# A change to a kernel

A Trainium2 kernel in raw Bass. Each change is traced through the code before it is run; then its result is given, and at the end why.

## The inputs

From the reference program:

~~~python
kernel_name = 'mk_gnn_preln_d4_gnn_r32_1d6e05'
~~~

The reference program's inputs, by name, type and shape:

~~~text
x: float32 [50000, 128]
src: int32 [25000]
dst: int32 [25000]
edge_type_16: int32 [25000]
L0_gnn_q_w0: float32 [128, 128]
L0_gnn_q_b0: float32 [128]
L0_gnn_k_w0: float32 [128, 128]
L0_gnn_k_b0: float32 [128]
L0_gnn_v_w0: float32 [128, 128]
L0_gnn_v_b0: float32 [128]
L0_gnn_s_w0: float32 [128, 128]
L0_gnn_s_b0: float32 [128]
L0_gnn_q_w1: float32 [128, 128]
L0_gnn_q_b1: float32 [128]
L0_gnn_k_w1: float32 [128, 128]
L0_gnn_k_b1: float32 [128]
L0_gnn_v_w1: float32 [128, 128]
L0_gnn_v_b1: float32 [128]
L0_gnn_s_w1: float32 [128, 128]
L0_gnn_s_b1: float32 [128]
L1_gnn_Wl0: float32 [128, 256]
L1_gnn_bl0: float32 [256]
L1_gnn_Wr0: float32 [128, 256]
L1_gnn_Wl1: float32 [256, 128]
L1_gnn_bl1: float32 [128]
L1_gnn_Wr1: float32 [256, 128]
L2_gnn_rates: float32 [16]
L2_gnn_W1: float32 [128, 128]
L2_gnn_b1: float32 [128]
L2_gnn_W2: float32 [256, 128]
L2_gnn_b2: float32 [128]
L2_gnn_e1_w: float32 [16, 64]
L2_gnn_e1_b: float32 [64]
L2_gnn_e2_w: float32 [64, 128]
L2_gnn_e2_b: float32 [128]
L3_gnn_bases: float32 [8, 128, 128]
L3_gnn_coefficients: float32 [16, 8]
L3_gnn_w_self: float32 [128, 128]
~~~

## The kernel

This version passes the check below. Parts that the changes do not touch are left out, as marked.

~~~python
from contextlib import ExitStack
import concourse.bass as bass
from concourse import mybir
F32 = mybir.dt.float32
I32 = mybir.dt.int32
ALU = mybir.AluOpType
ACT = mybir.ActivationFunctionType
N = 50000
E = 25000
D = 128
P = 128
T = 4
GROUP = T * P
CHAINS = 4
NG = -(-E // (CHAINS * GROUP)) * CHAINS
# ... lines 16 to 20 left out
HEADS = 4
REL = 16
BASES = 8
FAR = 1e30
# ... lines 25 to 30 left out
        self.sem, self.unit, self.per, self.primed = sem, unit, per * unit, per * unit if primed else 0
    def at(self, i, k=1):
        return self.sem, i * self.per + (self.primed - self.per + k * self.unit)
    def done(self, i):
        return self.sem, i * self.per + self.primed
    def before(self, i):
        assert self.primed > 0
        return self.sem, i * self.per + (self.primed - self.per)
class Phase:
    def __init__(self, nc, name, chains=CHAINS):
        self.nc, self.name, self.stack, self.sems, self.counts = nc, name, ExitStack(), [], []
        self.chains, self.turns = range(chains), NG // chains
        self.waits_stood = self.sem("waits_stood")
    def sb(self, name, shape, dtype=F32):
        return self.stack.enter_context(self.nc.sbuf_tensor(f"{self.name}_{name}", shape, dtype))
    def psum(self, name, shape):
        return self.stack.enter_context(self.nc.psum_tensor(f"{self.name}_{name}", shape, F32))
    def sbs(self, name, shape, dtype=F32):
        return [self.sb(f"{name}{u}", shape, dtype) for u in self.chains]
# ... lines 50 to 52 left out
    def down(self, i, u):
        return (NG + len(self.chains) - 1 - u) - len(self.chains) * i
# ... lines 55 to 60 left out
    def each(self, name, per=1, unit=1, primed=False, soft=False):
        all_chains = [Count(self.sem(f"{name}{u}"), per, unit, primed) for u in self.chains]
        if primed:
            self.counts += [(c, soft) for c in all_chains]
        return all_chains
    def walk(self, eng, steps, step):
        lag = [u * steps // len(self.chains) for u in self.chains]
        def turn(i, last, now):
            for k in range(1, steps + 1):
                for u in self.chains:
                    if k > lag[u] and now:
                        step(k - lag[u], i, u)
                    if k <= lag[u] and last:
                        step(k - lag[u] + steps, i - 1, u)
        turn(1, False, True)
# ... lines 76 to 81 stand in the diff
        for n, (c, by_gpsimd) in enumerate(self.counts):
            if by_gpsimd != soft:
                continue
            if c.unit == 16:
                eng.dma_start(cell[0:1, n:n + 1], anything[0:1, n:n + 1]).then_inc(c.sem, c.primed)
            else:
                eng.sem_inc(c.sem, c.primed)
# ... lines 89 to 92 left out
class Norm:
    def __init__(self, ph, per=1, name="norm"):
# ... lines 95 to 97 left out
        self.scale = ph.sbs(f"{name}_scale", [P, T])
        self.shift = ph.sbs(f"{name}_shift", [P, T])
        self.step = ph.each(f"{name}_step", per=6 * per)
        self.root = ph.each(f"{name}_root", per=per)
        self.out = ph.each(f"{name}_out", per=per)
    def vector_stats(self, dve, u, i, k, src, w=P):
        st, part, step = self.stats[u], self.part[u], self.step[u]
        for j in range(T):
            ins = dve.bn_stats(st[:w, j, :], src[:w, j, :])
# ... lines 107 to 122 left out
        step = self.step[u]
# ... lines 124 to 135 left out
def turn_to_features(pe, bank, tokens, ident, w=P):
    for j in range(T):
        ins = pe.transpose(bank[:, j, :w], tokens[:w, j, :], ident[:w, :w])
    return ins
def turn_to_tokens(pe, bank, features, ident, w=P):
    for j in range(T):
        ins = pe.transpose(bank[:w, j, :], features[:, j, :w], ident[:, :])
    return ins
def product_features(pe, bank, weight, features, start=True, stop=True, w=P):
    return pe.matmul(bank[:, :, :w], weight, features[:, :, :w], start=start, stop=stop)
def product_tokens(pe, bank, features, weight, w=P):
    for j in range(T):
        ins = pe.matmul(bank[:w, j, :], features[:, j, :w], weight, start=True, stop=True)
# ... lines 149 to 151 left out
        ins = pe.matmul(bank[:, t, :], tokens[:, t, :], same[:, 0, t, :], start=True, stop=True)
    return ins
def add_carry(dve, out, bank, same, carry, u, i):
    for n, t in enumerate(reversed(range(T))):
        if n:
            dve.wait_ge(*carry[u].at(i, n))
            col = out[u][:, t + 1, 0:1]
        elif u:
            dve.wait_ge(*carry[u - 1].done(i))
            col = out[u - 1][:, 0, 0:1]
        else:
            dve.wait_ge(*carry[-1].before(i))
            col = out[-1][:, 0, 0:1]
        dve.scalar_tensor_tensor(out=out[u][:, t, :], in0=same[:, 1, t, :], scalar=col,
                                 in1=bank[:, t, :], op0=ALU.mult, op1=ALU.add).then_inc(carry[u].sem, 1)
def last_of(signal, u, i):
    return signal[u - 1].done(i) if u else signal[-1].before(i)
def group_of(dram, g):
    return dram[bass.ds(g, 1)].rearrange("o p f -> (o p) f")
def table_rows(table, g):
    return table[bass.ds(g * GROUP, GROUP), :].rearrange("(p j) d -> p (j d)", j=T)
def flat(x):
    return x.rearrange("p j d -> p (j d)")
def load_weights(eng, sem, what):
    for to, of in what:
        eng.dma_start(to, of).then_inc(sem, 16)
    return 16 * len(what)
def column(vector):
    return vector.rearrange("(p o) -> p o", o=1)
# ... lines 181 to 187 stand in the diff
    col = ph.sbs("dst_col", [P, T], I32)
    rowf = ph.sbs("dst_rowf", [P, GROUP + 2])
    colf = ph.sbs("dst_colf", [P, T])
    same = ph.sbs("same", [P, 2, T, P])
# ... lines 192 to 200 stand in the diff
    slot_id = ph.sbs("slot_id", [P, T], I32)
    start_rows = ph.sb("start_rows", [N // 400, 400], I32)
    before = ph.sb("before", [P, P])
    spare = ph.sb("spare", [P, T], I32)
    source = ph.sbs("source", [P, GROUP], I32)
    source_col = ph.sbs("source_col", [P, T], I32)
# ... lines 207 to 212 left out
    add_row = ph.sbs("add_row", [P, T], I32)
    bank = ph.banks()
    source_in = ph.each("source_in", per=2, unit=16)
# ... lines 216 to 218 left out
    adds = ph.each("adds", per=2, primed=True)
    adds_out = ph.each("adds_out", unit=16, primed=True)
    spared = ph.each("spared")
    ones_in = ph.sem("ones_in")
# ... lines 223 to 234 stand in the diff
    puts = ph.each("puts", primed=True)
# ... lines 236 to 239 left out
    turns = ph.sem("scatter_turns")
    with nc.Block() as block:
        @block.sync
        def _(sp):
# ... lines 244 to 249 stand in the diff
                    g = ph.down(i, u)
                    sp.wait_ge(*rows_f[u].before(i))
                    ph.stand(sp)
                    sp.dma_start(row[u][:, :], over_partitions(s["dst_line"][bass.ds(g * GROUP, GROUP + 2)])
# ... lines 254 to 256 left out
                    ph.stand(sp)
                    sp.wait_ge(*slots_in[u].before(i))
                    ph.stand(sp)
# ... lines 260 to 262 left out
                    sp.wait_ge(*adds[u].before(i))
                    ph.stand(sp)
                    sp.dma_start(source[u][:, :], over_partitions(s["src_line"][bass.ds(g * GROUP, GROUP)])
                                 ).then_inc(source_in[u].sem, 16)
# ... lines 267 to 275 stand in the diff
                    act.activation(rowf[u][:, :], row[u][:, :], ACT.Copy).then_inc(rows_f[u].sem, 1)
                    act.wait_ge(*source_in[u].done(i))
# ... lines 278 to 313 stand in the diff
                                      one_col[:, 0:1], start=(a == 0), stop=False)
# ... lines 315 to 327 stand in the diff
                        line = rowf[u][:, 1 + t * P:1 + (t + 1) * P]
                        nxt = 1 + (t + 1) * P
# ... lines 330 to 348 stand in the diff
                                             ).then_inc(puts[u].sem, 1)
                    dve.wait_ge(*source_f[u].at(i))
                    dve.wait_ge(*repeats_mm[u].before(i))
                    for a in range(T):
                        ins = dve.tensor_scalar(equal[u][:, a, :], source[u][:, :], source_colf[u][:, a:a + 1],
                                                None, ALU.is_equal)
                    ins.then_inc(equal_made[u].sem, 1)
                    dve.wait_ge(*equal_made[u].at(i, 1))
                    for a in range(T):
# ... lines 358 to 388 stand in the diff
            pl.iota(start_rows[:, :], pattern=[[1, 400]], base=SLOTS, channel_multiplier=400
# ... lines 390 to 394 left out
            with pl.Fori(1, ph.turns + 1) as i:
                for u in ph.chains:
                    g = ph.down(i, u)
                    pl.wait_ge(*puts[u].at(i))
                    ph.stand(pl)
                    pl.dma_start(group_of(s["put_rows"], g), put[u][:, :]).then_inc(put_out[u].sem, 16)
# ... lines 401 to 410 left out
    ph = Phase(nc, "dense")
    cell = ph.sb("cell", [1, P])
    ident = ph.sb("ident", [P, P])
# ... lines 414 to 426 left out
    h_f = ph.sbs("h_f", [P, T, P])
# ... lines 428 to 430 left out
    bank = ph.banks()
# ... lines 432 to 438 left out
    turned = ph.each("turned", per=4)
# ... lines 440 to 443 left out
    x_ready = ph.each("x_ready", per=3)
# ... lines 445 to 452 left out
    idx = ph.sbs("idx", [P, 2, T], I32)
    found = ph.sbs("found", [P, 2, T], I32)
    ends = [[ph.sb(f"ends{u}{k}", [P, T, D]) for k in range(2)] for u in ph.chains]
    idx_in = ph.each("idx_in", unit=16)
# ... lines 457 to 476 left out
    def walk(eng, step):
        def turn(i, last, now, following):
            for k in range(1, STEPS + 1):
                for u in ph.chains:
                    if k > LAG[u] and u in now:
                        step(k - LAG[u], i, u, now[u], following.get(u))
                    if k <= LAG[u] and u in last:
                        step(k - LAG[u] + STEPS, i - 1, u, last[u], now.get(u))
        turn(1, {}, FULL, FULL)
        with eng.Fori(2, NODE_TURNS - 1) as i:
            turn(i, FULL, FULL, FULL)
        turn(NODE_TURNS - 1, FULL, FULL, LAST)
        turn(NODE_TURNS, FULL, LAST, {})
        turn(NODE_TURNS + 1, LAST, {}, {})
# ... lines 491 to 503 left out
            def step(k, i, u, wd, next_wd):
                if k == 4 and next_wd:
                    load_x(i + 1, u, next_wd)
                elif k == 6:
                    store(1, t1_ready[u].at(i), i, u, wd)
                elif k == 7:
                    store(2, norm.out[u].at(i, 2), i, u, wd)
                elif k == 9:
                    store(3, t3_ready[u].at(i), i, u, wd)
                elif k == 12:
                    store(4, t4_ready[u].at(i), i, u, wd)
                elif k == 13:
                    store(5, t5_ready[u].at(i), i, u, wd)
                elif k == 16:
                    store(7, out_ready[u].at(i), i, u, wd)
# ... lines 519 to 622 left out
            def add(to, a, b, wd):
                return dve.tensor_tensor(to[:wd, :, :], a, b, ALU.add)
# ... lines 625 to 710 left out
    def load(sp):
        load_weights(sp, rates_in, what)
        sp.wait_ge(rates_in, 16 * len(what))
        ph.stand(sp)
        sp.dma_start(ph_cell[:, :], w["ident"][0:1, 0:1]).then_inc(weights_in, 16)
# ... lines 716 to 723 left out
    def vector(dve, row, done, col=None):
# ... lines 725 to 737 left out
    return {"load": load, "tensor": tensor, "vector": vector}
def attend_edges(nc, w, s, level):
    first = level == 0
    ph = Phase(nc, f"logits{level}")
    cell = ph.sb("cell", [1, P])
    ident = ph.sb("ident", [P, P])
# ... lines 744 to 750 left out
    src_f, dst_f, x_f = (ph.sbs(n, [P, T, P]) for n in ("src_f", "dst_f", "x_f"))
    q_f, qk_f, value = (ph.sbs(n, [P, T, P]) for n in ("q_f", "qk_f", "value"))
    mask = ph.sbs("mask", [HEADS, 2, GROUP])
    logit = ph.sbs("logit", [HEADS, 2, GROUP])
    idx = ph.sbs("idx", [P, 2, T], I32)
    bank = ph.banks()
# ... lines 757 to 761 left out
    idx_in = ph.each("idx_in", unit=16)
    turned = ph.each("turned", per=3 if first else 2, primed=True)
# ... lines 764 to 884 left out
                        act.dma_start(group_of(s["h_f"], g), flat(dst_f[u][:, :, :])).then_inc(stored[u].sem, 16)
                        act.dma_start(group_of(s["x_f"], g), flat(x_f[u][:, :, :])).then_inc(stored[u].sem, 16)
# ... lines 887 to 936 left out
    ph = Phase(nc, f"softmax{level}")
    cell = ph.sb("cell", [1, P])
    ident, ws = ph.sb("ident", [P, P]), ph.sb("ws", [P, D])
# ... lines 940 to 943 left out
    h_f, x_f = ph.sbs("h_f", [P, T, P]), ph.sbs("x_f", [P, T, P])
    same = ph.sbs("same", [P, 2, T, P])
    mask = ph.sbs("mask", [HEADS, 2, GROUP])
# ... lines 947 to 950 left out
    guarded, inverse = (ph.sbs(n, [P, T, HEADS]) for n in ("guarded", "inverse"))
    inverse_row, skip, mean, mixed, g_f = (ph.sbs(n, [P, T, P]) for n in
                                           ("inverse_row", "skip", "mean", "mixed", "g_f"))
    row, h1_f = ph.sbs("row", [P, T, D]), ph.sbs("h1_f", [P, T, P])
    bank = ph.banks()
# ... lines 956 to 1002 left out
                                 group_of(s["same"], g)).then_inc(same_in[u].sem, 16)
# ... lines 1004 to 1006 left out
                        sp.dma_start(flat(x_f[u][:, :, :]), group_of(s["x_f"], g)).then_inc(x_in[u].sem, 16)
# ... lines 1008 to 1094 left out
                        act.dma_start(group_of(s["h_f"], g), flat(h1_f[u][:, :, :])).then_inc(stored[u].sem, 16)
# ... lines 1096 to 1162 left out
class Gather:
    def __init__(self, ph, s, level):
        self.ph, self.s, self.table = ph, s, s["table"][level]
        self.idx = ph.sbs("idx", [P, T], I32)
        self.rows = ph.sbs("rows", [P, T, D])
        self.same = ph.sbs("same", [P, 2, T, P])
        self.sums = ph.sbs("sums", [P, T, P])
        self.idx_in = ph.each("idx_in", unit=16)
# ... lines 1171 to 1173 left out
        self.carry = ph.each("carry", per=T, primed=True)
        self.zeros_set = ph.sem("sums_zero")
    def load(self, sp, u, i):
        sp.wait_ge(*self.rows_in[u].before(i))
        self.ph.stand(sp)
        sp.dma_start(self.idx[u][:, :], group_of(self.s["end_rows"], self.ph.down(i, u))[:, 0:T]
                     ).then_inc(self.idx_in[u].sem, 16)
        sp.wait_ge(*self.carry[u].before(i))
        self.ph.stand(sp)
        sp.dma_start(self.same[u][:, :, :, :].rearrange("p a j d -> p (a j d)"),
                     group_of(self.s["same"], self.ph.down(i, u))).then_inc(self.same_in[u].sem, 16)
    def gather(self, pl, u, i):
        pl.wait_ge(*self.idx_in[u].at(i))
        pl.wait_ge(*self.mm[u].before(i))
        self.ph.stand(pl)
        for t in range(T):
            pl.indirect_dma_start(self.rows[u][:, t, :], None, self.table,
                                  bass.IndirectOffsetOnAxis(ap=self.idx[u][:, t:t + 1], axis=0)
                                  ).then_inc(self.rows_in[u].sem, 16)
    def multiply(self, pe, u, i, bank):
        pe.wait_ge(*self.same_in[u].at(i))
        pe.wait_ge(*self.rows_in[u].done(i))
        sum_over_runs(pe, bank, self.rows[u], self.same[u]).then_inc(self.mm[u].sem, 1)
    def zero(self, dve):
        dve.memset(self.sums[-1][:, :, :], 0.0).then_inc(self.zeros_set, 1)
        dve.wait_ge(self.zeros_set, 1)
    def collect(self, dve, u, i, bank):
# ... lines 1201 to 1207 stand in the diff
    cell = ph.sb("cell", [1, P])
# ... lines 1209 to 1211 left out
    h_f, x_f, rate = (ph.sbs(n, [P, T, P]) for n in ("h_f", "x_f", "rate"))
    mean, next_x, row = (ph.sbs(n, [P, T, P]) for n in ("mean", "next_x", "row"))
    g3_f = [[ph.sb(f"g3_f{u}{k}", [P, T, P]) for k in range(2)] for u in ph.chains]
    bank = ph.banks()
    ga = Gather(ph, s, 2)
# ... lines 1217 to 1221 left out
    x_ready, row_ready = ph.each("x_ready", primed=True), ph.each("row_ready", primed=True)
# ... lines 1223 to 1241 left out
                    sp.dma_start(flat(h_f[u][:, :, :]), group_of(s["h_f"], g)).then_inc(h_in[u].sem, 16)
# ... lines 1243 to 1245 left out
                    sp.dma_start(flat(x_f[u][:, :, :]), group_of(s["x1_f"], g)).then_inc(x_in[u].sem, 16)
# ... lines 1247 to 1296 left out
                    act.dma_start(group_of(s["x_f"], g), flat(next_x[u][:, :, :])).then_inc(stored[u].sem, 16)
# ... lines 1298 to 1304 left out
            def step(k, i, u):
                if k == 2:
                    ga.collect(dve, u, i, bank[u][0])
                    dve.wait_ge(*ga.carry[u].done(i))
                    dve.wait_ge(*x_in[u].done(i))
                    dve.tensor_tensor(mean[u][:, :, :], ga.sums[u][:, :, :], rate[u][:, :, :], ALU.mult
                                      ).then_inc(mean_ready[u].sem, 1)
                elif k == 4:
                    dve.wait_ge(*skip_mm[u].at(i))
                    dve.wait_ge(*stored[u].before(i))
                    dve.scalar_tensor_tensor(out=flat(next_x[u][:, :, :]), in0=flat(bank[u][0][:, :, :]),
                                             scalar=b_l1[:, :], in1=flat(x_f[u][:, :, :]), op0=ALU.add,
                                             op1=ALU.add).then_inc(x_ready[u].sem, 1)
# ... lines 1318 to 1320 left out
    ph = Phase(nc, "sage1")
    cell = ph.sb("cell", [1, P])
    ident, w1, eps = ph.sb("ident", [P, P]), ph.sb("w1", [P, D]), ph.sb("eps", [P, 1])
    x_f, rate, root = (ph.sbs(n, [P, T, P]) for n in ("x_f", "rate", "root"))
    mean, next_x, h, h_f, scaled, row = (ph.sbs(n, [P, T, P]) for n in
                                         ("mean", "next_x", "h", "h_f", "scaled", "row"))
    bank = ph.banks()
    ga = Gather(ph, s, 3)
# ... lines 1329 to 1331 left out
    mean_ready, x_ready = ph.each("mean_ready"), ph.each("x_ready", primed=True)
    turned, h_ready = ph.each("turned", per=3), ph.each("h_ready")
# ... lines 1334 to 1350 left out
                    sp.dma_start(flat(x_f[u][:, :, :]), group_of(s["x_f"], g)).then_inc(x_in[u].sem, 16)
# ... lines 1352 to 1384 left out
            def step(k, i, u):
                if k == 3:
                    norm.scalar_root(act, u, i, 0, eps)
                elif k == 4:
                    norm.scalar_apply(act, u, i, 0, h[u], bank[u][1])
                elif k == 7:
                    g = ph.down(i, u)
                    act.wait_ge(*turned[u].at(i, 3))
                    act.wait_ge(*stored[u].before(i))
                    act.activation(flat(row[u][:, :, :]), flat(bank[u][0][:, :, :]), ACT.Copy
                                   ).then_inc(row_ready[u].sem, 1)
                    act.dma_start(group_of(s["x1_f"], g), flat(next_x[u][:, :, :])).then_inc(stored[u].sem, 16)
                    act.dma_start(group_of(s["g_f"], g), flat(scaled[u][:, :, :])).then_inc(stored[u].sem, 16)
                    act.wait_ge(*row_ready[u].at(i))
                    act.dma_start(table_rows(s["table"][4], g), flat(row[u][:, :, :])).then_inc(stored[u].sem, 16)
# ... lines 1400 to 1433 left out
    ph = Phase(nc, "gcn0")
    cell = ph.sb("cell", [1, P])
    ident, w2 = ph.sb("ident", [P, P]), ph.sb("w2", [P, D])
    b_1, rate_col = ph.sb("b_1", [P, 1]), ph.sb("rate_col", [P, 1])
    own, root = ph.sbs("own", [P, T, P]), ph.sbs("root", [P, T, P])
    both, mean, g_f, scaled, row = (ph.sbs(n, [P, T, P]) for n in ("both", "mean", "g_f", "scaled", "row"))
    bank = ph.banks()
    ga = Gather(ph, s, 4)
    weights_in, rate_steps, rates_set = ph.sem("weights_in"), ph.sem("rate_steps"), ph.sem("rates_set")
    own_in = ph.each("own_in", per=2, unit=16)
    both_ready, mean_ready, g_ready = ph.each("both_ready"), ph.each("mean_ready"), ph.each("g_ready")
    w2_mm, scaled_ready = ph.each("w2_mm"), ph.each("scaled_ready", primed=True)
    turned, row_ready = ph.each("turned"), ph.each("row_ready", primed=True)
# ... lines 1447 to 1475 left out
            def step(k, i, u):
                if k == 1:
                    pe.wait_ge(*row_ready[u].before(i))
                    ga.multiply(pe, u, i, bank[u][0])
                elif k == 2:
                    pe.wait_ge(*g_ready[u].at(i))
                    product_features(pe, bank[u][1], w2[:, :], g_f[u]).then_inc(w2_mm[u].sem, 1)
                elif k == 3:
                    pe.wait_ge(*scaled_ready[u].at(i))
                    turn_to_tokens(pe, bank[u][0], scaled[u], ident).then_inc(turned[u].sem, 1)
# ... lines 1486 to 1489 left out
            def step(k, i, u):
                if k == 2:
                    act.wait_ge(*mean_ready[u].at(i))
                    act.activation(flat(g_f[u][:, :, :]), flat(mean[u][:, :, :]), ACT.Relu, bias=b_1[:, :]
                                   ).then_inc(g_ready[u].sem, 1)
                elif k == 4:
                    g = ph.down(i, u)
                    act.wait_ge(*turned[u].at(i))
                    act.wait_ge(*stored[u].before(i))
                    act.activation(flat(row[u][:, :, :]), flat(bank[u][0][:, :, :]), ACT.Copy
                                   ).then_inc(row_ready[u].sem, 1)
                    act.dma_start(group_of(s["h_f"], g), flat(scaled[u][:, :, :])).then_inc(stored[u].sem, 16)
                    act.wait_ge(*row_ready[u].at(i))
                    act.dma_start(table_rows(s["table"][5], g), flat(row[u][:, :, :])).then_inc(stored[u].sem, 16)
# ... lines 1504 to 1530 left out
def gcn_out(nc, out, w, s):
    ph = Phase(nc, "gcn1")
    cell = ph.sb("cell", [1, P])
    ident, b_2, eps = ph.sb("ident", [P, P]), ph.sb("b_2", [P, 1]), ph.sb("eps", [P, 1])
    w_self = ph.sb("w_self", [P, D])
    own, root, x_f = (ph.sbs(n, [P, T, P]) for n in ("own", "root", "x_f"))
    both, mean, next_x, row, h_f = (ph.sbs(n, [P, T, P]) for n in ("both", "mean", "next_x", "row", "h_f"))
    last, out_row = ph.sbs("last", [P, T, P]), ph.sbs("out_row", [P, T, D])
    put = ph.sbs("put", [P, T], I32)
    bank = ph.banks()
    ga = Gather(ph, s, 5)
    norm = Norm(ph)
    weights_in, eps_set = ph.sem("weights_in"), ph.sem("eps_set")
    own_in, put_in = ph.each("own_in", per=3, unit=16), ph.each("put_in", unit=16)
    both_ready, mean_ready = ph.each("both_ready"), ph.each("mean_ready")
    x_ready = ph.each("x_ready", primed=True)
    turned, h_ready = ph.each("turned", per=3), ph.each("h_ready")
# ... lines 1548 to 1550 left out
    scattered = ph.each("scattered", per=T, unit=16, primed=True, soft=True)
    WHAT = [(ident[:, :], w["ident"]), (b_2[:, :], column(w["b2"])), (w_self[:, :], w["w_self"])]
    loaded = 16 * len(WHAT)
    with nc.Block() as block:
        @block.sync
# ... lines 1556 to 1573 stand in the diff
            def scatter(i, u):
                pl.wait_ge(*put_in[u].at(i))
                pl.wait_ge(*out_ready[u].at(i))
                ph.stand(pl)
                for t in range(T):
# ... lines 1579 to 1592 stand in the diff
        def _(pe):
            pe.wait_ge(weights_in, loaded)
            def step(k, i, u):
                if k == 1:
                    pe.wait_ge(*out_ready[u].before(i))
                    ga.multiply(pe, u, i, bank[u][0])
                elif k == 3:
                    pe.wait_ge(*x_ready[u].at(i))
                    turn_to_tokens(pe, bank[u][1], next_x[u], ident).then_inc(turned[u].sem, 1)
                elif k == 5:
                    pe.wait_ge(*norm.out[u].at(i))
                    turn_to_features(pe, bank[u][0], row[u], ident).then_inc(turned[u].sem, 1)
                elif k == 6:
                    pe.wait_ge(*h_ready[u].at(i))
                    product_features(pe, bank[u][1], w_self[:, :], h_f[u]).then_inc(self_mm[u].sem, 1)
                elif k == 7:
                    pe.wait_ge(*last_ready[u].at(i))
                    turn_to_tokens(pe, bank[u][0], last[u], ident).then_inc(turned[u].sem, 1)
# ... lines 1611 to 1667 left out
def relations(nc, out, w, s):
    ph = Phase(nc, "relational")
# ... lines 1670 to 1676 left out
    kind, one_hot = ph.sbs("kind", [REL, GROUP], I32), ph.sbs("one_hot", [REL, GROUP])
    source, source_col = ph.sbs("source", [P, GROUP], I32), ph.sbs("source_col", [P, T], I32)
# ... lines 1679 to 1681 left out
    add_row = ph.sbs("add_row", [P, T], I32)
# ... lines 1683 to 1686 left out
    kind_in, source_in = ph.each("kind_in", unit=16), ph.each("source_in", per=2, unit=16)
    idx_in, add_row_in = ph.each("idx_in", unit=16), ph.each("add_row_in", unit=16)
    rows_in = ph.each("rows_in", per=T, unit=16, soft=True)
    hot_ready = ph.each("hot_ready", primed=True)
    source_f, equal_ready = ph.each("source_f"), ph.each("equal_ready", primed=True)
    coef_mm, coef_ready = ph.each("coef_mm"), ph.each("coef_ready")
    turned, row_ready = ph.each("turned", primed=True), ph.each("row_ready")
# ... lines 1694 to 1696 left out
    added = ph.each("added", per=T, unit=16, primed=True, soft=True)
# ... lines 1698 to 1701 left out
    with nc.Block() as block:
        @block.sync
# ... lines 1704 to 1727 stand in the diff
            pl.iota(number[:, :], pattern=[[0, 1]], base=0, channel_multiplier=1).then_inc(number_set, 1)
            def gather(i, u):
                pl.wait_ge(*idx_in[u].at(i))
                pl.wait_ge(*turned[u].before(i))
                ph.stand(pl)
                for t in range(T):
                    pl.indirect_dma_start(rows[u][:, t, :], None, s["table"][6],
                                          bass.IndirectOffsetOnAxis(ap=idx[u][:, t:t + 1], axis=0)
                                          ).then_inc(rows_in[u].sem, 16)
            def add(i, u):
                pl.wait_ge(*add_row_in[u].at(i))
                pl.wait_ge(*total_ready[u].at(i))
                pl.wait_ge(*last_of(added, u, i))
                ph.stand(pl)
                for t in range(T):
# ... lines 1743 to 1756 stand in the diff
        def _(pe):
            pe.wait_ge(weights_in, loaded)
            def step(k, i, u):
                if k == 1:
                    pe.wait_ge(*rows_in[u].done(i))
                    pe.wait_ge(*total_ready[u].before(i))
                    turn_to_features(pe, turn_bank[u], rows[u], ident).then_inc(turned[u].sem, 1)
                    pe.wait_ge(*hot_ready[u].at(i))
                    pe.wait_ge(*weighted[u].before(i))
                    for t in range(T):
                        ins = pe.matmul(coef_bank[u][:, t, 0:BASES], one_hot[u][:, t * P:(t + 1) * P],
                                        table[:, :], start=True, stop=True)
                    ins.then_inc(coef_mm[u].sem, 1)
                elif k <= 1 + T:
                    t = k - 2
                    for half in range(2):
                        if t == 0:
                            pe.wait_ge(*(coef_ready if half else row_ready)[u].at(i))
                        else:
                            pe.wait_ge(*weighted[u].at(i, (t - 1) * BASES + 4 * (half + 1)))
                        ins = pe.matmul(based[u][:, 4 * half:4 * half + 4, :], row_f[u][:, t, :],
# ... lines 1778 to 1882 left out
def kernel(**inputs):
# ... lines 1884 to 1891 left out
    def scratch(name, shape, dtype=F32):
        return nc.dram_tensor(name, shape, dtype, kind="Internal").ap()
    s = {k: w[k] for k in ("dst_line", "dst_cols", "dst_around", "edge_ends", "slot_rows", "edge_type", "src_line",
                           "src_cols")}
    s["table"] = {n: scratch(f"table{n}", (ROWS if n < 6 else SLOTS, D)) for n in range(1, 7)}
    s["row_of_node"] = scratch("row_of_node", (N, 1), I32)
    s["put_rows"] = scratch("put_rows", (NG, P, T), I32)
    s["add_rows"] = scratch("add_rows", (NG, P, T), I32)
    s["end_rows"] = scratch("end_rows", (NG, P, 2 * T), I32)
# ... lines 1901 to 1907 stand in the diff
    gnn(nc, w["x"], out, w, s)
    r = run_bass_kernel_spmd(nc, [{f"in_{k}": a for k, a in arrays.items()}], core_ids=[0])
    return r.results[0]["out_x"][:N]
~~~

## The check

Each version is built for the chip and then run in the instruction-level simulator with its race detector on. The run must end, and the outputs must be finite and agree with the reference within bounds. A version can fail by a data race, a semaphore race, a deadlock, NaN or inf, wrong values, a read of memory that it has not written, or a refusal by the build. The simulator fills memory that was never written with NaN and refuses most reads of bytes that still belong to an earlier tile.

## Change 1, to the kernel above

~~~diff
--- before.py
+++ after.py
@@ -76,6 +76,24 @@
         with eng.Fori(2, self.turns + 1) as i:
             turn(i, True, True)
         turn(self.turns + 1, True, False)
+    def ahead_and_behind(self, eng, early, late):
+        half = len(self.chains) // 2
+        def turn(i, last, following):
+            for u in self.chains:
+                if following:
+                    early(i + 1, u)
+                if u >= half:
+                    late(i, u - half)
+                elif last:
+                    late(i - 1, u + half)
+        for u in self.chains:
+            early(1, u)
+        turn(1, False, True)
+        with eng.Fori(2, self.turns) as i:
+            turn(i, True, True)
+        turn(self.turns, True, False)
+        for u in range(half):
+            late(self.turns, u + half)
     def stand(self, eng):
         eng.sem_inc(self.waits_stood, 1)
     def prime(self, eng, cell, anything, soft=False):
@@ -181,7 +199,7 @@
 def over_partitions(vector, n=P):
     return vector.partition_broadcast(n)
 def edge_structure(nc, w, s):
-    ph = Phase(nc, "edges", 2)
+    ph = Phase(nc, "edges")
     cell = ph.sb("cell", [1, P])
     one_col = ph.sb("ones", [P, P])
     row = ph.sbs("dst_row", [P, GROUP + 2], I32)
@@ -192,9 +210,10 @@
     mask = ph.sbs("mask", [HEADS, 2, GROUP])
     differ = ph.sbs("differ", [HEADS, 2, GROUP])
     deg = ph.sbs("deg", [P, T, P])
-    rec = ph.sbs("rec", [1, 2, GROUP])
-    clip = ph.sbs("clip", [1, GROUP])
-    root = ph.sbs("root", [1, GROUP])
+    ident = ph.sb("ident", [P, P])
+    clip_root = ph.sbs("clip_root", [P, 2, T])
+    inverse = ph.sbs("inverse", [P, 2, T])
+    deg_row = ph.sbs("deg_row", [2 * T, P])
     around = ph.sbs("around", [P, 3, T], I32)
     put = ph.sbs("put", [P, T], I32)
     hit = ph.sbs("hit", [P, T])
@@ -223,12 +242,14 @@
     row_in = ph.each("row_in", per=2, unit=16)
     rows_f = ph.each("rows_f", primed=True)
     same_made = ph.each("same_made", primed=True)
-    mask_made = ph.each("mask_made", per=2)
+    mask_made = ph.each("mask_made", primed=True)
     deg_mm = ph.each("deg_mm")
     carry = ph.each("deg_carry", per=T, primed=True)
     clipped = ph.each("clipped")
     rooted = ph.each("rooted")
-    degs = ph.each("degs")
+    deg_turned = ph.each("deg_turned", per=2)
+    inverted = ph.each("inverted")
+    degs = ph.each("degs", primed=True)
     same_out = ph.each("same_out", per=3, unit=16, primed=True)
     around_in = ph.each("around_in", per=2, unit=16)
     hits = ph.each("hits")
@@ -244,6 +265,7 @@
             ph.prime(sp, cell, w["ident"])
             sp.dma_start(one_col[:, :], w["ones"]).then_inc(ones_in, 16)
             sp.dma_start(before[:, :], w["before"]).then_inc(ones_in, 16)
+            sp.dma_start(ident[:, :], w["ident"]).then_inc(ones_in, 16)
             sp.dma_start(spare[:, :], w["spare_rows"]).then_inc(ones_in, 16)
             with sp.Fori(1, ph.turns + 1) as i:
                 for u in ph.chains:
@@ -267,9 +289,9 @@
                     sp.dma_start(source_col[u][:, :], group_of(s["src_cols"], g)).then_inc(source_in[u].sem, 16)
         @block.scalar
         def _(act):
-            act.wait_ge(ones_in, 48)
-            with act.Fori(1, ph.turns + 1) as i:
-                for u in ph.chains:
+            act.wait_ge(ones_in, 64)
+            def step(k, i, u):
+                if k == 1:
                     act.wait_ge(*row_in[u].done(i))
                     act.wait_ge(*same_made[u].before(i))
                     act.activation(colf[u][:, :], col[u][:, :], ACT.Copy)
@@ -278,36 +300,48 @@
                     act.wait_ge(*equal_made[u].before(i))
                     act.activation(source_colf[u][:, :], source_col[u][:, :], ACT.Copy
                                    ).then_inc(source_f[u].sem, 1)
-                for u in ph.chains:
+                elif k == 2:
+                    act.wait_ge(*same_made[u].at(i))
+                    act.wait_ge(*same_out[u].before(i))
+                    act.activation(mask[u][:, :, :].rearrange("p a d -> p (a d)"),
+                                   differ[u][:, :, :].rearrange("p a d -> p (a d)"), ACT.Copy, scale=-FAR
+                                   ).then_inc(mask_made[u].sem, 1)
+                elif k == 5:
                     act.wait_ge(*clipped[u].at(i))
-                    act.activation(root[u][:, :], deg[u][0:1, :, :].rearrange("p j d -> p (j d)"), ACT.Sqrt,
-                                   bias=one_col[0:1, 0:1]).then_inc(rooted[u].sem, 1)
-                for u in ph.chains:
+                    act.activation(clip_root[u][:, 1, :], bank[u][0][:, :, 0], ACT.Sqrt,
+                                   bias=one_col[:, 0:1]).then_inc(rooted[u].sem, 1)
+                elif k == 7:
+                    act.wait_ge(*deg_turned[u].at(i, 2))
+                    act.wait_ge(*same_out[u].before(i))
+                    act.activation(deg_row[u][:, :], bank[u][0][0:2 * T, 0, :], ACT.Copy
+                                   ).then_inc(degs[u].sem, 1)
+                elif k == 8:
                     g = ph.down(i, u)
-                    act.wait_ge(*same_made[u].at(i))
                     act.dma_start(group_of(s["same"], g), same[u][:, :, :, :].rearrange("p a j d -> p (a j d)")
                                   ).then_inc(same_out[u].sem, 16)
-                    act.wait_ge(*mask_made[u].at(i, 2))
+                    act.wait_ge(*mask_made[u].at(i))
                     act.dma_start(group_of(s["masks"], g), mask[u][:, :, :].rearrange("p a d -> p (a d)")
                                   ).then_inc(same_out[u].sem, 16)
                     act.wait_ge(*degs[u].at(i))
-                    act.dma_start(group_of(s["degrees"], g), rec[u][:, :, :].rearrange("p a d -> p (a d)")
-                                  ).then_inc(same_out[u].sem, 16)
+                    act.dma_start(group_of(s["degrees"], g), deg_row[u][:, :]).then_inc(same_out[u].sem, 16)
                     act.wait_ge(*adds[u].done(i))
                     act.dma_start(group_of(s["add_rows"], g), add_row[u][:, :]).then_inc(adds_out[u].sem, 16)
+            ph.walk(act, 8, step)
             for u in ph.chains:
                 act.wait_ge(*same_out[u].done(ph.turns))
                 act.wait_ge(*adds_out[u].done(ph.turns))
         @block.tensor
         def _(pe):
-            pe.wait_ge(ones_in, 48)
-            with pe.Fori(1, ph.turns + 1) as i:
-                for u in ph.chains:
+            pe.wait_ge(ones_in, 64)
+            def step(k, i, u):
+                if k == 2:
                     pe.wait_ge(*same_made[u].at(i))
+                    pe.wait_ge(*degs[u].before(i))
                     product_features(pe, bank[u][0], one_col[:, :], same[u][:, 0, :, :]
                                      ).then_inc(deg_mm[u].sem, 1)
-                for u in ph.chains:
+                elif k == 3:
                     pe.wait_ge(*equal_made[u].done(i))
+                    pe.wait_ge(*adds[u].before(i))
                     for t in range(T):
                         for a in range(t):
                             pe.matmul(bank[u][1][:, t, 0:1], equal[u][:, a, t * P:(t + 1) * P],
@@ -315,13 +349,24 @@
                         ins = pe.matmul(bank[u][1][:, t, 0:1], equal_before[u][:, t, :], one_col[:, 0:1],
                                         start=(t == 0), stop=True)
                     ins.then_inc(repeats_mm[u].sem, 1)
+                elif k == 4:
+                    pe.wait_ge(*carry[u].done(i))
+                    for t in range(T):
+                        ins = pe.matmul(bank[u][0][:, t, 0:1], deg[u][:, t, :], ident[:, 0:1], start=True,
+                                        stop=True)
+                    ins.then_inc(deg_turned[u].sem, 1)
+                elif k == 6:
+                    pe.wait_ge(*inverted[u].at(i))
+                    pe.transpose(bank[u][0][0:2 * T, 0, :], inverse[u][:, :, :].rearrange("p a j -> p (a j)"),
+                                 ident[:, :]).then_inc(deg_turned[u].sem, 1)
+            ph.walk(pe, 8, step)
         @block.vector
         def _(dve):
             dve.memset(deg[-1][:, :, :], 0.0).then_inc(rows_made, 1)
             dve.wait_ge(rows_made, 1)
-            dve.wait_ge(ones_in, 48)
-            with dve.Fori(1, ph.turns + 1) as i:
-                for u in ph.chains:
+            dve.wait_ge(ones_in, 64)
+            def step(k, i, u):
+                if k == 1:
                     dve.wait_ge(*rows_f[u].at(i))
                     dve.wait_ge(*same_out[u].before(i))
                     for t in range(T):
@@ -330,19 +375,16 @@
                         dve.tensor_scalar(same[u][:, 0, t, :], line, colf[u][:, t:t + 1], None, ALU.is_equal)
                         dve.tensor_scalar(same[u][:, 1, t, :], line, rowf[u][:, nxt:nxt + 1], None,
                                           ALU.is_equal)
+                    dve.wait_ge(*mask_made[u].before(i))
                     at = rowf[u][0:HEADS, 1:GROUP + 1]
                     dve.tensor_tensor(differ[u][:, 0, :], at, rowf[u][0:HEADS, 0:GROUP], ALU.not_equal)
                     dve.tensor_tensor(differ[u][:, 1, :], at, rowf[u][0:HEADS, 2:GROUP + 2],
                                       ALU.not_equal).then_inc(same_made[u].sem, 1)
-                    dve.wait_ge(*same_made[u].at(i))
-                    dve.tensor_scalar(mask[u][:, 0, :], differ[u][:, 0, :], -FAR, None, ALU.mult
-                                      ).then_inc(mask_made[u].sem, 1)
-                    dve.tensor_scalar(mask[u][:, 1, :], differ[u][:, 1, :], -FAR, None, ALU.mult
-                                      ).then_inc(mask_made[u].sem, 1)
                     dve.wait_ge(*around_in[u].done(i))
                     dve.wait_ge(*put_out[u].before(i))
                     dve.tensor_tensor(hit[u][:, :], around[u][:, 0, :], around[u][:, 1, :],
                                       ALU.is_equal).then_inc(hits[u].sem, 1)
+                elif k == 2:
                     dve.wait_ge(*hits[u].at(i))
                     dve.scalar_tensor_tensor(out=put[u][:, :], in0=hit[u][:, :], scalar=NO_ROW,
                                              in1=around[u][:, 0, :], op0=ALU.mult, op1=ALU.add
@@ -358,31 +400,29 @@
                         ins = dve.tensor_tensor(equal_before[u][:, a, :], equal[u][:, a, a * P:(a + 1) * P],
                                                 before[:, :], ALU.mult)
                     ins.then_inc(equal_made[u].sem, 1)
-                for u in ph.chains:
+                elif k == 3:
+                    dve.wait_ge(*deg_mm[u].at(i))
+                    add_carry(dve, deg, bank[u][0], same[u], carry, u, i)
+                elif k == 4:
                     dve.wait_ge(*repeats_mm[u].at(i))
                     dve.wait_ge(*adds_out[u].before(i))
                     dve.tensor_scalar(repeated[u][:, :], bank[u][1][:, :, 0], 0.0, None, ALU.is_gt)
                     dve.tensor_tensor(to_spare[u][:, :], spare[:, :], source_col[u][:, :], ALU.subtract
                                       ).then_inc(adds[u].sem, 1)
-                for u in ph.chains:
-                    dve.wait_ge(*deg_mm[u].at(i))
-                    add_carry(dve, deg, bank[u][0], same[u], carry, u, i)
-                    dve.wait_ge(*carry[u].done(i))
-                    dve.tensor_scalar(clip[u][:, :], deg[u][0:1, :, :].rearrange("p j d -> p (j d)"), 1.0,
-                                      None, ALU.max).then_inc(clipped[u].sem, 1)
-                for u in ph.chains:
-                    dve.wait_ge(*clipped[u].at(i))
-                    dve.reciprocal(rec[u][:, 0, :], clip[u][:, :])
-                    dve.wait_ge(*rooted[u].at(i))
-                    dve.reciprocal(rec[u][:, 1, :], root[u][:, :]).then_inc(degs[u].sem, 1)
-                for u in ph.chains:
+                elif k == 5:
+                    dve.wait_ge(*deg_turned[u].at(i, 1))
+                    dve.tensor_scalar(clip_root[u][:, 0, :], bank[u][0][:, :, 0], 1.0, None, ALU.max
+                                      ).then_inc(clipped[u].sem, 1)
                     dve.wait_ge(*adds[u].at(i, 1))
                     dve.tensor_tensor(offset[u][:, :], repeated[u][:, :], to_spare[u][:, :],
                                       ALU.mult).then_inc(spared[u].sem, 1)
-                for u in ph.chains:
+                elif k == 6:
+                    dve.wait_ge(*rooted[u].at(i))
+                    dve.reciprocal(inverse[u][:, :, :], clip_root[u][:, :, :]).then_inc(inverted[u].sem, 1)
                     dve.wait_ge(*spared[u].at(i))
                     dve.tensor_tensor(add_row[u][:, :], offset[u][:, :], source_col[u][:, :],
                                       ALU.add).then_inc(adds[u].sem, 1)
+            ph.walk(dve, 8, step)
         @block.gpsimd
         def _(pl):
             ph.prime(pl, cell, w["ident"], soft=True)
@@ -1201,7 +1241,7 @@
         dve.wait_ge(*self.mm[u].at(i))
         add_carry(dve, self.sums, bank, self.same[u], self.carry, u, i)
 def degree_row(s, g, which, n=P):
-    row = s["degrees"][bass.ds(g, 1)].rearrange("o p f -> (o p f)")[which * GROUP:(which + 1) * GROUP]
+    row = s["degrees"][bass.ds(g, 1), which * T:(which + 1) * T].rearrange("o p f -> (o p f)")
     return over_partitions(row, n)
 def sage_hidden(nc, w, s):
     ph = Phase(nc, "sage0")
@@ -1556,18 +1596,19 @@
         def _(sp):
             ph.prime(sp, cell, w["ident"])
             load_weights(sp, weights_in, WHAT)
-            with sp.Fori(1, ph.turns + 1) as i:
-                for u in ph.chains:
-                    g = ph.down(i, u)
-                    ga.load(sp, u, i)
-                    sp.wait_ge(*x_ready[u].before(i))
-                    ph.stand(sp)
-                    sp.dma_start(flat(own[u][:, :, :]), group_of(s["h_f"], g)).then_inc(own_in[u].sem, 16)
-                    sp.dma_start(flat(root[u][:, :, :]), degree_row(s, g, 1)).then_inc(own_in[u].sem, 16)
-                    sp.dma_start(flat(x_f[u][:, :, :]), group_of(s["x1_f"], g)).then_inc(own_in[u].sem, 16)
-                    sp.wait_ge(*scattered[u].before(i))
-                    ph.stand(sp)
-                    sp.dma_start(put[u][:, :], group_of(s["put_rows"], g)).then_inc(put_in[u].sem, 16)
+            def load(i, u):
+                g = ph.down(i, u)
+                ga.load(sp, u, i)
+                sp.wait_ge(*x_ready[u].before(i))
+                ph.stand(sp)
+                sp.dma_start(flat(own[u][:, :, :]), group_of(s["h_f"], g)).then_inc(own_in[u].sem, 16)
+                sp.dma_start(flat(root[u][:, :, :]), degree_row(s, g, 1)).then_inc(own_in[u].sem, 16)
+                sp.dma_start(flat(x_f[u][:, :, :]), group_of(s["x1_f"], g)).then_inc(own_in[u].sem, 16)
+            def load_put(i, u):
+                sp.wait_ge(*scattered[u].before(i))
+                ph.stand(sp)
+                sp.dma_start(put[u][:, :], group_of(s["put_rows"], ph.down(i, u))).then_inc(put_in[u].sem, 16)
+            ph.ahead_and_behind(sp, load, load_put)
         @block.gpsimd
         def _(pl):
             ph.prime(pl, cell, w["ident"], soft=True)
@@ -1579,14 +1620,7 @@
                     pl.indirect_dma_start(
                         out, bass.IndirectOffsetOnAxis(ap=put[u][:, t:t + 1], axis=0), out_row[u][:, t, :],
                         None, bounds_check=N - 1, oob_is_err=False).then_inc(scattered[u].sem, 16)
-            for u in ph.chains:
-                ga.gather(pl, u, 1)
-            with pl.Fori(1, ph.turns) as i:
-                for u in ph.chains:
-                    ga.gather(pl, u, i + 1)
-                    scatter(i, u)
-            for u in ph.chains:
-                scatter(ph.turns, u)
+            ph.ahead_and_behind(pl, lambda i, u: ga.gather(pl, u, i), scatter)
             for u in ph.chains:
                 pl.wait_ge(*scattered[u].done(ph.turns))
         @block.tensor
@@ -1704,24 +1738,26 @@
         def _(sp):
             ph.prime(sp, cell, w["ident"])
             load_weights(sp, weights_in, WHAT)
-            with sp.Fori(1, ph.turns + 1) as i:
-                for u in ph.chains:
-                    g = ph.down(i, u)
-                    sp.wait_ge(*turned[u].before(i))
-                    ph.stand(sp)
-                    sp.dma_start(idx[u][:, :], group_of(s["end_rows"], g)[:, T:2 * T]).then_inc(idx_in[u].sem, 16)
-                    sp.wait_ge(*hot_ready[u].before(i))
-                    ph.stand(sp)
-                    sp.dma_start(kind[u][:, :], over_partitions(s["edge_type"][bass.ds(g * GROUP, GROUP)], REL)
-                                 ).then_inc(kind_in[u].sem, 16)
-                    sp.wait_ge(*equal_ready[u].before(i))
-                    ph.stand(sp)
-                    sp.dma_start(source[u][:, :], over_partitions(s["src_line"][bass.ds(g * GROUP, GROUP)])
-                                 ).then_inc(source_in[u].sem, 16)
-                    sp.dma_start(source_col[u][:, :], group_of(s["src_cols"], g)).then_inc(source_in[u].sem, 16)
-                    sp.wait_ge(*added[u].before(i))
-                    ph.stand(sp)
-                    sp.dma_start(add_row[u][:, :], group_of(s["add_rows"], g)).then_inc(add_row_in[u].sem, 16)
+            def load(i, u):
+                g = ph.down(i, u)
+                sp.wait_ge(*turned[u].before(i))
+                ph.stand(sp)
+                sp.dma_start(idx[u][:, :], group_of(s["end_rows"], g)[:, T:2 * T]).then_inc(idx_in[u].sem, 16)
+                sp.wait_ge(*hot_ready[u].before(i))
+                ph.stand(sp)
+                sp.dma_start(kind[u][:, :], over_partitions(s["edge_type"][bass.ds(g * GROUP, GROUP)], REL)
+                             ).then_inc(kind_in[u].sem, 16)
+                sp.wait_ge(*equal_ready[u].before(i))
+                ph.stand(sp)
+                sp.dma_start(source[u][:, :], over_partitions(s["src_line"][bass.ds(g * GROUP, GROUP)])
+                             ).then_inc(source_in[u].sem, 16)
+                sp.dma_start(source_col[u][:, :], group_of(s["src_cols"], g)).then_inc(source_in[u].sem, 16)
+            def load_add_rows(i, u):
+                sp.wait_ge(*added[u].before(i))
+                ph.stand(sp)
+                sp.dma_start(add_row[u][:, :], group_of(s["add_rows"], ph.down(i, u))
+                             ).then_inc(add_row_in[u].sem, 16)
+            ph.ahead_and_behind(sp, load, load_add_rows)
         @block.gpsimd
         def _(pl):
             ph.prime(pl, cell, w["ident"], soft=True)
@@ -1743,14 +1779,7 @@
                     pl.indirect_dma_start(
                         out, bass.IndirectOffsetOnAxis(ap=add_row[u][:, t:t + 1], axis=0), total[u][:, t, :],
                         None, compute_op=ALU.add).then_inc(added[u].sem, 16)
-            for u in ph.chains:
-                gather(1, u)
-            with pl.Fori(1, ph.turns) as i:
-                for u in ph.chains:
-                    gather(i + 1, u)
-                    add(i, u)
-            for u in ph.chains:
-                add(ph.turns, u)
+            ph.ahead_and_behind(pl, gather, add)
             for u in ph.chains:
                 pl.wait_ge(*added[u].done(ph.turns))
         @block.tensor
@@ -1901,7 +1930,7 @@
     s["same"] = scratch("same_runs", (NG, P, 2 * GROUP))
     s["masks"] = scratch("run_masks", (NG, HEADS, 2 * GROUP))
     s["logit"] = scratch("logits", (NG, HEADS, 2 * GROUP))
-    s["degrees"] = scratch("degrees", (NG, 1, 2 * GROUP))
+    s["degrees"] = scratch("degrees", (NG, 2 * T, P))
     for name in ("h_f", "x_f", "g_f", "x1_f", "value"):
         s[name] = scratch(f"slots_{name}", (NG, P, GROUP))
     s["x_ends"] = [scratch(f"x_ends{k}", (NG, P, GROUP)) for k in range(2)]
~~~

### Trace

**Step 1. Hunks in order.**
- `Phase.ahead_and_behind`: new loop helper for early/late work.
- `edge_structure`: `Phase(nc, "edges", 2)` becomes the default 4 chains, so turns go from 26 to 13.
- Buffers: `rec`, `clip`, `root` go. `ident`, `clip_root`, `inverse` `[P,2,T]` and `deg_row` `[8,P]` come.
- Counts: `mask_made` becomes primed with per=1, `degs` primed, `deg_turned` (per=2) and `inverted` are new.
- SP: a fourth constant DMA, `ones_in` waits become 64.
- Scalar, tensor and vector programs go from per-turn loops to `ph.walk(..., 8, step)`. The degree path becomes: matmul to column 0 of `bank[u][0]`, clip and root, reciprocal, transpose, copy.
- `degree_row` and scratch `degrees` become `(NG, 2*T, P)`.
- `gcn_out` and `relations`: SP and gpsimd use `ahead_and_behind`.

**Step 2. Helper by hand.** NG = 13*4 = 52, turns = 13, half = 2. Prologue: early(1,0..3). turn 1: early(2,0), early(2,1), early(2,2), late(1,0), early(2,3), late(1,1). turn 7: early(8,0), late(6,2), early(8,1), late(6,3), early(8,2), late(7,0), early(8,3), late(7,1). turn 13 has no early: late(12,2), late(12,3), late(13,0), late(13,1); the tail gives late(13,2), late(13,3). `Fori(2, self.turns)` covers 2..12. Every pair occurs once. `down` yields 51 at (1,0) and 0 at (13,3).

**Step 3. Does the accumulate order survive?** `add` waits `last_of(added, u, i)`: chain 0 needs chain 3 of turn i-1. The late sequence is (i-1,2),(i-1,3),(i,0),(i,1), exactly that order, so no add waits on one issued behind it.

**Step 4. Can SP and gpsimd lock?** Call S the walk length, with lags 0, S/4, S/2, 3S/4. gather(i+1,0) needs `mm` of (i,0), tick S(i-1)+1. Output rows written by then belong to turn i-1 or earlier and need scatters of turn i-2, the last of which is late(i-2,3) in turn i-1, already issued. gather(i+1,3) needs tick S(i-1)+3S/4+1, again only turn i-2 scatters. late(i,1) finishes near Si+S/4 and needs gather(i+1,0), issued earlier. late(i,2) needs gather(i+1,1), also earlier. On SP, load_put(i,1) sits behind load(i+1,3), which waits `x_ready` of (i,3); that needs no scatter of (i,1). In relations the same argument applies to `turned[u].before`, since step 1 waits `total_ready[u].before(i)`, of turn i-1. The writers of `total` are left out. No cycle appears. `put` and `add_row` keep their `scattered`/`added` `.before(i)` guards.

**Step 5. Edge walk, lags 0,2,4,6.** Cross-engine waits, same chain: act 1 before DVE 1; act 2 after DVE 1; pe 2 after DVE 1; DVE 2 after act 1; DVE 3 after pe 2; pe 3 after DVE 2; DVE 4 after pe 3; pe 4 after DVE 3; DVE 5 after pe 4; act 5 after DVE 5; DVE 6 after act 5; pe 6 after DVE 6; act 7 after pe 6; act 8 after DVE 6. All go forward in step, or are one-way within a step (act 1 to DVE 1, DVE 5 to act 5, DVE 6 to pe 6). Next-turn waits, such as DVE 1 on `same_out[u].before(i)` from act 8, point to an earlier tick. Carry: chain 3 turn i-1 step 3 runs at k=1 (1-6+8=3), chain 0 step 3 at k=3, chain 1 at 5, chain 2 at 7. `carry[-1].before(i)` is therefore met.

**Step 6. SP and gpsimd in edges.** SP for (i+1,1) sits behind `adds[0].before(i+1)`, DVE step 6 at tick 8i-2; chain 1 needs its rows at 8i+3. For chain 3, behind `adds[2]` at 8i+2, needed at 8i+7. No lock. The scatter lines using `scatter_turns` and `slots_in` are left out, so whether they name a chain count cannot be read.

**Step 7. `bank[u][0]`.** Product in step 2, guarded by `degs[u].before(i)` (act's last read). DVE reads in step 3; pe 4 waits `carry[u].done(i)` before writing column 0. DVE reads it after `deg_turned.at(i,1)`=2i-1; act reads only after `clipped`, so two readers never meet in the bank, which the Trainium skill's PSUM page makes an error even for reads. pe 6 waits `inverted`, behind both reads. Each column matmul has start=True and accumulates nothing, so cleared bits in the bank do no harm. `bank[u][1]` gains `adds[u].before(i)`, covering DVE step 4. Four chains by two banks is eight, as in the phases already using four.

**Step 8. SBUF hazards.** `mask` was DVE's, now act's: it waits `same_made.at(i)` and `same_out.before(i)`. `differ` rewrite waits `mask_made[u].before(i)`: value i, primed 1, right for turn 1. Its DMA waits at(i)=i+1. The `same` DMA lost its own wait, yet act step 2 took `same_made.at(i)`. `deg` rewrite of turn i+1 follows DVE's `deg_turned.at(i,1)` wait, so pe has read it. `inverse` rewrite is reached through `deg_turned` of the next turn, after the transpose. `clip_root[:,0]` RAW into the reciprocal goes by `clipped` to act to `rooted`. `deg_row` waits `same_out.before(i)`, then its DMA waits `degs.at(i)`. `hit`: `hits.at(i)` still precedes its read.

**Step 9. Values.** `deg` is the same on every partition (ones product). out[p,t] = deg[0,t,p]. clip_root[p,0,t]=max(deg,1), [p,1,t]=sqrt(deg+1). The transpose of [128,8] gives [8,128], row a*T+t. Flat offset a*512+t*128+p matches the old layout. Copy with scale -FAR gives 0 or -1e30.

**Step 10. Legality and size.** `ident` is loaded under `ones_in`, 4*16=64. fp32 PSUM operands are on PE, DVE and ACT. Visible edge buffers are about 31 KiB a chain, 124 KiB for four, below 208. Semaphores: 24 names times 4 and a few single ones, against the 256 on the core, of which some are reserved. A gpsimd wait on `ones_in` is not printed.

**Step 11. `degree_row`.** The slice `[ds(g,1), 4a:4a+4]` has o of stride 1024, count 1, and p of stride 128, count 4. Merging `(o p f)` is 512 contiguous elements; a builder that refuses merging a count-1 dimension of other stride would stop it. The Trainium skill does not say, and the bytes named are correct.

**Step 12. Weighing.** No printed line breaks an order or a value. The riskiest new access is the reuse of `bank[u][0]` for column, transpose and product, closed by `pe.wait_ge(*inverted[u].at(i))` and `pe.wait_ge(*degs[u].before(i))`. What remains is the count-1 merge and the unseen scatter lines. The forecast is a pass.

Verdict before the run: it passes the check (chance of passing: 82 in 100).

### Result

The version passed the check.

## Why change 1 passed

A near version deadlocked:

~~~text
DeadlockException: Deadlock detected!
simulate(): machine quiescent with 5 timeline(s) still parked — deadlock:
  Core 0: SP waits for PL, PL waits for SP.
  The program has branches, so an instruction said to be still to come may never run.
  Core 0: SP is stuck at I-12553 (EventSemaphore, just before kernel.py:1610): gcn1_scattered0 (Sem180) is 64 and must be >= 128. PL I-12795 (DMACopy, kernel.py:1619) would add 16, but comes 20 instructions after I-12762, where PL is stuck; 11 more instructions would add to it.
[cut]
~~~

From that version to this one (the hunks that bear on the fault; one other is left out):

~~~diff
--- before.py
+++ after.py
@@ -77,22 +77,22 @@
             turn(i, True, True)
         turn(self.turns + 1, True, False)
-    def gather_ahead(self, pl, gather, scatter):
+    def ahead_and_behind(self, eng, early, late):
         half = len(self.chains) // 2
         def turn(i, last, following):
             for u in self.chains:
                 if following:
-                    gather(i + 1, u)
+                    early(i + 1, u)
                 if u >= half:
-                    scatter(i, u - half)
+                    late(i, u - half)
                 elif last:
-                    scatter(i - 1, u + half)
+                    late(i - 1, u + half)
         for u in self.chains:
-            gather(1, u)
+            early(1, u)
         turn(1, False, True)
-        with pl.Fori(2, self.turns) as i:
+        with eng.Fori(2, self.turns) as i:
             turn(i, True, True)
         turn(self.turns, True, False)
         for u in range(half):
-            scatter(self.turns, u + half)
+            late(self.turns, u + half)
     def stand(self, eng):
         eng.sem_inc(self.waits_stood, 1)
@@ -1597,16 +1597,17 @@
             ph.prime(sp, cell, w["ident"])
             load_weights(sp, weights_in, WHAT)
-            with sp.Fori(1, ph.turns + 1) as i:
-                for u in ph.chains:
-                    g = ph.down(i, u)
-                    ga.load(sp, u, i)
-                    sp.wait_ge(*x_ready[u].before(i))
-                    ph.stand(sp)
-                    sp.dma_start(flat(own[u][:, :, :]), group_of(s["h_f"], g)).then_inc(own_in[u].sem, 16)
-                    sp.dma_start(flat(root[u][:, :, :]), degree_row(s, g, 1)).then_inc(own_in[u].sem, 16)
-                    sp.dma_start(flat(x_f[u][:, :, :]), group_of(s["x1_f"], g)).then_inc(own_in[u].sem, 16)
-                    sp.wait_ge(*scattered[u].before(i))
-                    ph.stand(sp)
-                    sp.dma_start(put[u][:, :], group_of(s["put_rows"], g)).then_inc(put_in[u].sem, 16)
+            def load(i, u):
+                g = ph.down(i, u)
+                ga.load(sp, u, i)
+                sp.wait_ge(*x_ready[u].before(i))
+                ph.stand(sp)
+                sp.dma_start(flat(own[u][:, :, :]), group_of(s["h_f"], g)).then_inc(own_in[u].sem, 16)
+                sp.dma_start(flat(root[u][:, :, :]), degree_row(s, g, 1)).then_inc(own_in[u].sem, 16)
+                sp.dma_start(flat(x_f[u][:, :, :]), group_of(s["x1_f"], g)).then_inc(own_in[u].sem, 16)
+            def load_put(i, u):
+                sp.wait_ge(*scattered[u].before(i))
+                ph.stand(sp)
+                sp.dma_start(put[u][:, :], group_of(s["put_rows"], ph.down(i, u))).then_inc(put_in[u].sem, 16)
+            ph.ahead_and_behind(sp, load, load_put)
         @block.gpsimd
         def _(pl):
@@ -1620,5 +1621,5 @@
                         out, bass.IndirectOffsetOnAxis(ap=put[u][:, t:t + 1], axis=0), out_row[u][:, t, :],
                         None, bounds_check=N - 1, oob_is_err=False).then_inc(scattered[u].sem, 16)
-            ph.gather_ahead(pl, lambda i, u: ga.gather(pl, u, i), scatter)
+            ph.ahead_and_behind(pl, lambda i, u: ga.gather(pl, u, i), scatter)
             for u in ph.chains:
                 pl.wait_ge(*scattered[u].done(ph.turns))
@@ -1738,22 +1739,24 @@
             ph.prime(sp, cell, w["ident"])
             load_weights(sp, weights_in, WHAT)
-            with sp.Fori(1, ph.turns + 1) as i:
-                for u in ph.chains:
-                    g = ph.down(i, u)
-                    sp.wait_ge(*turned[u].before(i))
-                    ph.stand(sp)
-                    sp.dma_start(idx[u][:, :], group_of(s["end_rows"], g)[:, T:2 * T]).then_inc(idx_in[u].sem, 16)
-                    sp.wait_ge(*hot_ready[u].before(i))
-                    ph.stand(sp)
-                    sp.dma_start(kind[u][:, :], over_partitions(s["edge_type"][bass.ds(g * GROUP, GROUP)], REL)
-                                 ).then_inc(kind_in[u].sem, 16)
-                    sp.wait_ge(*equal_ready[u].before(i))
-                    ph.stand(sp)
-                    sp.dma_start(source[u][:, :], over_partitions(s["src_line"][bass.ds(g * GROUP, GROUP)])
-                                 ).then_inc(source_in[u].sem, 16)
-                    sp.dma_start(source_col[u][:, :], group_of(s["src_cols"], g)).then_inc(source_in[u].sem, 16)
-                    sp.wait_ge(*added[u].before(i))
-                    ph.stand(sp)
-                    sp.dma_start(add_row[u][:, :], group_of(s["add_rows"], g)).then_inc(add_row_in[u].sem, 16)
+            def load(i, u):
+                g = ph.down(i, u)
+                sp.wait_ge(*turned[u].before(i))
+                ph.stand(sp)
+                sp.dma_start(idx[u][:, :], group_of(s["end_rows"], g)[:, T:2 * T]).then_inc(idx_in[u].sem, 16)
+                sp.wait_ge(*hot_ready[u].before(i))
+                ph.stand(sp)
+                sp.dma_start(kind[u][:, :], over_partitions(s["edge_type"][bass.ds(g * GROUP, GROUP)], REL)
+                             ).then_inc(kind_in[u].sem, 16)
+                sp.wait_ge(*equal_ready[u].before(i))
+                ph.stand(sp)
+                sp.dma_start(source[u][:, :], over_partitions(s["src_line"][bass.ds(g * GROUP, GROUP)])
+                             ).then_inc(source_in[u].sem, 16)
+                sp.dma_start(source_col[u][:, :], group_of(s["src_cols"], g)).then_inc(source_in[u].sem, 16)
+            def load_add_rows(i, u):
+                sp.wait_ge(*added[u].before(i))
+                ph.stand(sp)
+                sp.dma_start(add_row[u][:, :], group_of(s["add_rows"], ph.down(i, u))
+                             ).then_inc(add_row_in[u].sem, 16)
+            ph.ahead_and_behind(sp, load, load_add_rows)
         @block.gpsimd
         def _(pl):
~~~

The riskiest place is the order in which SP feeds gpsimd. In the near version gpsimd already ran gather (2,0), (2,1), (2,2) before scatter (1,0), while SP kept its plain loop, with `sp.wait_ge(*scattered[u].before(i))` inside each chain's load.

`scattered` has per=4, unit=16 and is primed with 64, so `before(i)` is 64i. The printed wait, 64 against 128, is therefore turn 2 of chain 0: it needs scatter (1,0). Behind that wait stands `ga.load(sp, 1, 2)`, whose `idx_in` gather (2,1) needs, and scatter (1,0) stands behind that gather. The message confirms SP's side and that PL's scatter comes after the instruction where PL is stuck. That this instruction is gather (2,1)'s `idx_in` wait is likely, since the message cut names no semaphore for it.

Here `ph.ahead_and_behind(sp, load, load_put)` gives SP gpsimd's own order: load (2,1) and load (2,2) are issued before `load_put(1, 0)`, and that call asks only for the primed 64. `load_put(2, 0)` comes in turn 2, when scatter (1,0) no longer depends on anything behind it. Relations uses the same split with `load_add_rows`. The deciding rule comes from the code: an in-order queue must not hold a wait ahead of work that the awaited event itself needs.

On a chip. No chip run of this version is shown, and a pass in the simulator leaves that open.

The trace in hindsight. The forecast was right. Steps 2 and 4 decided it: the hand-run order for turn 1, and the finding that SP's `load_put` sits behind loads that need no scatter of the same turn. 

Step 4 rested partly on left-out writers of `out_row` and `total`, step 7 on the left-out `ph.banks()`, and step 10 on left-out declarations. The pass settles for the build the count-1 merge in `degree_row` that step 11 left open, and for the simulator the unseen `scatter_turns` lines of step 6. Step 4 did not name the cycle that the old SP loop would have formed.

To carry over. When one in-order queue is changed to run some work ahead of other work, list the waits of each queue that feeds it in issue order, and check that no feeder waits on late work ahead of a load that this late work, or the early work queued ahead of it, needs.
